# A change to a kernel

A Trainium2 kernel in raw Bass. Each change is traced through the code before it is run; then its result is given, and at the end why.

## The inputs

The reference program's inputs, by name, type and shape:

~~~text
x: float32 [32, 64, 1024]
itok_B_0_15: int32 [32]
itok_B_0_2: int32 [32]
itok_B_3_7: int32 [32]
L0_cond_weights: float32 [16, 64, 64]
L1_cond_weights: float32 [16, 64, 64]
L2_cond_W: float32 [1024, 1024]
L2_cond_lora_A: float32 [5, 1024, 32]
L2_cond_lora_B_w: float32 [1024, 32]
L3_cond_weight: float32 [8, 1024, 1024]
~~~

## The kernel

This version passes the check below. Parts that the changes do not touch are left out, as marked.

~~~python
import contextlib
import itertools
import numpy as np
import concourse.bass as bass
from concourse import mybir
F32 = mybir.dt.float32
F32R = mybir.dt.float32r
I32 = mybir.dt.int32
ALU = mybir.AluOpType
ACT = mybir.ActivationFunctionType
AX = mybir.AxisListType
P = 128
B, T, D = 32, 64, 1024
NC_, NL, R, NA = 16, 5, 32, 8
KT = D // P
PAIRS = B // 2
CH = 4
CT = B * T // CH
CB = B // CH
CP = PAIRS // CH
ITEMS, OPERANDS = 16, 7
SLOTS = B // 2 + NA // 2
SURE = B // 2
ENDS = SURE - 1
LOOK = 2
RAW = 4
SEL = 4
RING = 12
UNIT = 2 * D
HALF = KT // 2
WARM, BRIDGE = 20, 6
BATCH0, BATCH1, SINGLE = (0, 5), (5, 5), (10, 1)
LOAD_A, LOAD_B = (11, 1), (12, 1)
THIS = (13, 4)
PLACE_A, PLACE_B, NEXT_A = (17, 2), (19, 2), (21, 2)
NEXT_B = PLACE_A
MORE = (23, 1)
END_AT = 6
WORD = 24
N_SLOTS, N_ACTIVE, ADAPTER = 0, 1, 2
HEAD = 16
PLACES = (PLACE_A, NEXT_A, PLACE_B)
AHEAD = {PLACE_A: 0, NEXT_A: 1, PLACE_B: 2}
C_E, C_B, C_TRI, C_AHEAD, C_PUT, C_SLOT = 0, NA, NA + B, NA + 2 * B, NA + 2 * B + 3, NA + 2 * B + 6
C_SIZE = C_SLOT + 3
def constants():
    consts = np.zeros((B, C_SIZE), np.float32)
    consts[:, C_E:C_E + NA] = np.arange(NA)
    consts[:, C_B:C_B + B] = np.arange(B)
    consts[:, C_TRI:C_TRI + B] = np.tril(np.ones((B, B)), -1)
    consts[:, C_AHEAD:C_AHEAD + 3] = [AHEAD[f] for f in PLACES]
    consts[:, C_PUT:C_PUT + 3] = [-2.0 ** f[0] for f in PLACES]
    consts[:, C_SLOT] = np.arange(B)
    consts[:, C_SLOT + 1] = 2 * np.arange(B)
    consts[:, C_SLOT + 2] = 2 * np.arange(B) + 1
    eye = np.concatenate([np.eye(P), np.concatenate([np.eye(T)] * 2)], axis=1).astype(np.float32)
    return consts, eye
def build(nc, xt, indices, w0t, w1, wt, lora_a, lora_b, w3t, plan_c, eye_c, out):
    at = [1152]
    def sb(name, shape, dtype, offset=None):
        size = 4 * int(np.prod(shape[1:]))
        if offset is None:
            offset = at[0]
            at[0] += (size + 31) // 32 * 32
        return nc.alloc_sbuf_tensor_at(name, shape, dtype, offset=offset)
    xT = sb("xT", [P, KT, B * T], F32)
    aT_at = at[0]
    aT = sb("aT", [P, 2, KT, CT], F32R)
    ring_at = at[0]
    ring = sb("ring", [P, RING * UNIT], F32R)
    raw = sb("raw", [P, RAW, D], F32)
    stage_at = at[0]
    stage = sb("stage", [P, 2, D], F32)
    st_at = at[0]
    st = sb("st", [P, 2, 2, P], F32R)
    eye = sb("eye", [P, P + T], F32)
    plan = sb("plan", [1, HEAD + SLOTS], I32)
    toks = sb("toks", [1, 3, B], I32)
    cells_at = at[0]
    cells = sb("cells", [B, 800], F32)
    last_mix = sb("last_mix", [P, P], F32, offset=cells_at)
    last_row = sb("last_row", [P, D], F32, offset=aT_at + 4 * KT * CT)
    asked = sb("asked", [B, B], I32)
    mix_tab = stage[:, 0, :]
    w1_s, w0_s = stage[:, 1, 0:D // 2], stage[:, 1, D // 2:D]
    w0_twice = mix_tab.rearrange("p (c h n) -> p c h n", h=2, n=T)
    b_split = sb("b_split", [P, D], F32R, offset=stage_at + 4 * D)
    low = sb("low", [P, CT], F32, offset=st_at)
    a_tab = sb("a_tab", [P, NL, KT, 2, R], F32R, offset=aT_at)
    a_sel = sb("a_sel", [P, SEL, KT, 2, 2, R], F32R, offset=aT_at + 4 * NL * KT * 2 * R)
    b_at = aT_at + 4 * (NL * KT * 2 * R + SEL * KT * 4 * R)
    b_diff = sb("b_diff", [P, CT], F32R, offset=b_at)
    low_split = sb("low_split", [P, 2, CT], F32R, offset=b_at + 4 * CT)
    assert b_at + 4 * 3 * CT <= ring_at
    tiles_of = lambda half: slice(HALF, KT) if half == 1 else slice(0, HALF)
    cols_of = lambda half: slice(D // 2, D) if half == 1 else slice(0, D // 2)
    chunk = lambda c: slice(CT * c, CT * (c + 1))
    four = lambda ap: ap.rearrange("p (k n) -> p k n", k=HALF)
    ring_f = sb("ring_f", [P, RING * UNIT], F32, offset=ring_at)
    def out_block(half, c):
        return xT[:, tiles_of(half), chunk(c)]
# ... lines 102 to 106 left out
    both_of = lambda q: ring[:, 2 * UNIT * q:2 * UNIT * (q + 1)].rearrange("p (t k n) -> p t k n", t=2, k=HALF)
    kw = four(raw[:, 0:2, :].rearrange("p a n -> p (a n)"))
    stg = four(raw[:, 2:4, :].rearrange("p a n -> p (a n)"))
    b_raw = raw[:, 0, :]
    b_less = raw[:, 1, 0:CT]
    a_raw = raw[:, 2:4, :].rearrange("p a n -> p (a n)")[:, 0:NL * KT * R]
    w1t, w2t, keep, b11 = out_block(2, 2), out_block(2, 3), out_block(1, 3), out_block(1, 2)
    def unit(g, part):
        return ring[:, g * UNIT + part * D:g * UNIT + (part + 1) * D]
    ps = [nc.alloc_psum_tensor(f"ps{i}", [P, 2, 512], F32) for i in range(4)]
    ps_low = ps[2]
    l2_banks = [ps[i][:, j, :] for i in (0, 1, 3) for j in range(2)]
    NB = len(l2_banks)
    FINAL = ("c11", "c21", "c12")
    def ps_l2(phase, j, o):
        return l2_banks[(HALF * (2 * phase + j) + o) % NB]
    def acc(i):
        return ps[(1, 3)[i % 2]]
    mixed_ps = [ps[0], ps[2]]
    END_COLS = (slice(0, 512), slice(512, 768), slice(768, D))
    def end_acc(p, part):
        return (acc(p)[:, 0, :], acc(1 - p)[:, 1, 0:256], acc(p)[:, 1, 256:512])[part]
    def end_ps(p, part):
        return (acc(1 - p)[:, 0, :], acc(p)[:, 0, 0:256], acc(1 - p)[:, 1, 0:256])[part]
    events = []
    low_events = lambda c: [("low", c, n) for n in range(CP)]
    events += [("P1", 0, o) for o in range(HALF)] + [("P1", 1, 0), ("P1", 1, 1)] + low_events(0)
    events += [("C11", 0, o) for o in range(HALF)] + [("P1", 1, 2), ("P1", 1, 3)] + low_events(1)
    events += [("C11", 1, o) for o in range(HALF)]
    for j in range(2):
        events += [(name, j, o) for name in ("P6", "P7", "C21") for o in range(HALF)]
    for j in range(2):
        events += low_events(2 + j)
        events += [(name, j, o) for name in ("C22", "C12") for o in range(HALF)]
    at_event = {e: n + 1 for n, e in enumerate(events)}
    x_last = [("low", 0, 3), ("low", 1, 3), ("C11", 0, 3), ("C11", 1, 3), ("P6", 0, 3), ("P7", 0, 3), ("C21", 0, 3),
              ("P6", 1, 3), ("P7", 1, 3), ("C21", 1, 3), ("C22", 0, 1), ("low", 2, 3), ("C12", 0, 3),
              ("C22", 1, 1), ("low", 3, 3), ("C12", 1, 3)]
    w_last = [("P1", 1, 3), ("C11", 1, 3), ("P6", 1, 3), ("P7", 1, 3), ("C21", 1, 3), ("C22", 1, 1), ("C12", 1, 3)]
    w_before = lambda w: max(v for v in range(w) if w_slot(v) == w_slot(w))
    IN_STG = ("a", "B12_0", "B12_1", "B11_1", "B11_0 again", "B22_0", "B11_1 again", "B22_1")
    in_stg = lambda name: 16 * (IN_STG.index(name) + 1)
    sem = {}
    def s(name):
        if name not in sem:
            sem[name] = nc.alloc_semaphore(name)
        return sem[name]
    def wait_l2(eng, event):
        eng.wait_ge(s("l2"), at_event[event])
    def x3_split(slot, k, start, n):
        at_slot = 2 * P * (slot % 2) + start
        return aT[:, 0, k, at_slot:at_slot + n]
    def r_tile(h):
        return aT[:, 1, 2 * h:2 * h + 2, :].rearrange("p k n -> p (k n)")
    tab = aT[:, 1, HALF:KT, :].rearrange("p k (c n) -> p (k c) n", n=P)
    def in_two(ap):
        return ap.rearrange("p (q n) -> p q n", q=2)
    def adapter_raw(t):
        return in_two(raw[:, t % RAW, :])
    def adapter_loaded(t, n):
        return s(f"raw{t % RAW}"), n * 32 + 16 * (t // RAW + 1)
    def low_parts_of(part):
        return ps_low[:, :, :].rearrange("p a (j t n) -> p (a j) t n", t=2, n=P)[:, :, part, :]
    def of_batch(ap, h):
        return ap.rearrange("p (j h n) -> p j h n", h=2, n=T)[:, :, h, :]
    def slot_word(eng, slot):
        return eng.value_load(plan[0:1, HEAD + slot:HEAD + slot + 1], min_val=0, max_val=2 ** WORD - 1)
    def get(word, field):
        return (word >> field[0]) & (2 ** field[1] - 1)
    def batches(word):
        return [get(word, BATCH0), get(word, BATCH1)]
    def ring_place(eng, word, field):
        return nc.s_assert_within(eng.snap(get(word, field) * (HALF * UNIT)), 0, (RING - HALF) * UNIT)
    def head(eng, i, lo, hi):
        return eng.value_load(plan[0:1, i:i + 1], min_val=lo, max_val=hi)
    BEFORE3, WBASE = HALF, HALF * OPERANDS
    def stored(slot):
        return s(f"stored{slot % 2}"), 32 * (slot // 2 + 1)
    def end_slot(eng, n_slots):
        more = eng.snap(n_slots & (SURE - 1))
        m = within(eng, more + ENDS, ENDS, SLOTS - 1)
        half = within(eng, ((more + 1) >> 1) + ENDS // 2, ENDS // 2, (SLOTS - 1) // 2)
        return m, half, *(eng.value_load(plan[0:1, bass.ds(m + (HEAD - back), 1)], min_val=0, max_val=2 ** WORD - 1)
                          for back in range(2))
    def within(eng, value, lo, hi):
        return nc.s_assert_within(eng.snap(value), lo, hi)
    def out_part(row, part, rows=slice(0, T)):
        return out[bass.ds(row, 1), rows, END_COLS[part]].rearrange("a t d -> (a t) d")
    with nc.Block() as block:
        @block.sync
        def _(sp):
# ... lines 198 to 201 left out
            def load_x(n, half, c):
                if n >= 3:
                    wait_l2(sp, x_last[n - 3])
                sp.dma_start(raw_of(x_slot(n)), x_block(half, c)).then_inc(s(f"x_in{n}"), 16)
            def load_w(w, out_half, in_half):
                if w >= 3:
                    wait_l2(sp, w_last[w_before(w)])
                sp.dma_start(raw_of(w_slot(w)), w_block(out_half, in_half)).then_inc(s(f"w_in{w}"), 16)
            def load_stg(half, c):
                sp.dma_start(stg, x_block(half, c)).then_inc(s("stg"), 16)
            def load_kw(src):
                sp.dma_start(kw, src).then_inc(s("kw"), 16)
            def load_keep(c):
                sp.dma_start(keep, x_block(2, c)).then_inc(s("keep"), 16)
# ... lines 216 to 259 left out
            def load_adapter(n, t0):
                e = sp.value_load(plan[0:1, bass.ds(n + ADAPTER, 1)], min_val=0, max_val=NA - 1)
                for t in range(t0, t0 + HALF):
                    sp.wait_ge(s("w_lo"), n * KT + (t + WBASE - RAW + 1))
                    src = w3t[bass.ds(e, 1), t * P:(t + 1) * P, :].rearrange("a p (q n) -> p (a q) n", q=2)
                    sp.dma_start(adapter_raw(t), src).then_inc(s(f"raw{t % RAW}"), 16)
            def first_adapters(k, t0):
                e = head(sp, ADAPTER + k, 0, NA - 1)
                for t in range(t0, t0 + HALF):
                    if k == 0 and t < RAW:
                        sp.wait_ge(s("x_lo"), HALF * (14 if t < 2 else 16))
                    else:
                        sp.wait_ge(s("w_lo"), KT * k + t + WBASE - RAW + 1)
                    src = w3t[bass.ds(e, 1), t * P:(t + 1) * P, :].rearrange("a p (q n) -> p (a q) n", q=2)
                    sp.dma_start(adapter_raw(t), src).then_inc(s(f"raw{t % RAW}"), 16)
            def store(p, word, name):
                rows, single = batches(word), get(word, SINGLE)
                with sp.If(single < 1):
                    for h in range(2):
                        sp.dma_start(out[bass.ds(rows[h], 1), :, :].rearrange("a t d -> (a t) d"),
                                     stage[h * T:(h + 1) * T, p, :]).then_inc(s(name), 16)
                with sp.Else():
                    for t in range(0, T, T // 2):
                        sp.dma_start(out[bass.ds(rows[0], 1), t:t + T // 2, :].rearrange("a t d -> (a t) d"),
                                     stage[t:t + T // 2, p, :]).then_inc(s(name), 16)
            def store_last(p, rows, single):
                def store_cols(h, cols, name):
                    sp.dma_start(out[bass.ds(rows[h], 1), :, cols].rearrange("a t d -> (a t) d"),
                                 stage[h * T:(h + 1) * T, p, cols]).then_inc(s(name), 16)
                front = slice(0, END_COLS[2].start)
                sp.wait_ge(s("end_out"), 2)
                store_cols(0, front, "end")
                with sp.If(single < 1):
                    store_cols(1, front, "end_pair")
                    sp.wait_ge(s("end_out2"), 1)
                    store_cols(1, END_COLS[2], "end_pair")
                    sp.wait_ge(s("end_pair"), 32)
# ... lines 297 to 300 left out
            with sp.If(n_active > 1):
                first_adapters(1, 0)
            def step(i, earlier):
                word = slot_word(sp, i)
                with sp.If(get(word, LOAD_A) > 0):
                    load_adapter(sp.snap(get(word, THIS)), HALF)
                with sp.If(get(word, MORE) > 0):
                    load_adapter(sp.snap(get(word, THIS) + 1), 0)
                if i:
                    if i >= 3:
                        sp.wait_ge(*stored(i - 3))
                    sp.wait_ge(s("staged"), 2 * i)
                    store((i - 1) % 2, earlier, f"stored{(i - 1) % 2}")
                return word
# ... lines 315 to 324 left out
            def last(p):
                sp.wait_ge(s("end_sum"), 2)
                store(1 - p, ahead, "end_ahead")
                store_last(p, end_rows, get(end_word, SINGLE))
# ... lines 329 to 335 left out
        def _(pool):
# ... lines 337 to 340 left out
            def adapter_eyes(t0, n):
                for t in range(t0, t0 + HALF):
                    pool.wait_ge(*adapter_loaded(t, n))
                    q, col = divmod(P * t, D // 2)
                    dst = adapter_raw(t)[:, q, col:col + P]
                    pool.tensor_tensor(dst, dst, eye[:, 0:P], ALU.add).then_inc(s("a_eye"), 1)
            def slot_lo(i, word, tiles=(0, KT)):
                which = batches(word)
                ks = slice(*tiles)
                before_it = 2 * i + 2 if i else 2 * (tiles[0] // HALF)
                for h in range(2):
                    pool.wait_ge(s("s_hi"), before_it + h + 1)
                    pool.tensor_tensor(x3_split(i, ks, P + h * T, T), xT[:, ks, bass.ds(which[h] * T, T)],
                                       as_f32(x3_split(i, ks, h * T, T)), ALU.subtract).then_inc(s("s_lo"), 1)
# ... lines 355 to 371 left out
                def whole(rows, c, cols):
                    one = as_f32(tab[rows, bass.ds(c, 1), :]).rearrange("p c n -> p (c n)")
                    return pool.tensor_tensor(last_mix[rows, cols], one[:, 0:T], one[:, T:P], ALU.add)
# ... lines 375 to 382 left out
            def w_eyes(dst, name):
                for k in range(HALF):
                    v = dst[:, k, P * k:P * (k + 1)]
                    pool.tensor_tensor(v, v, eye[:, 0:P], ALU.add).then_inc(s(name), 1)
# ... lines 387 to 402 left out
            n_slots, n_active = head(pool, N_SLOTS, SURE, SLOTS), head(pool, N_ACTIVE, 1, NA)
            def step(i, earlier, word):
                following = slot_word(pool, i + 1)
                slot_lo(i + 1, following)
# ... lines 407 to 427 left out
        def _(act):
# ... lines 429 to 433 left out
            def w_hi(w, src, ks=slice(0, HALF)):
                act.activation(hi_of(w_slot(w))[:, ks, :], src[:, ks, :], ACT.Copy).then_inc(s("w_hi"), ks.stop - ks.start)
            def x_hi(n, src, ks=slice(0, HALF)):
                act.activation(hi_of(x_slot(n))[:, ks, :], src[:, ks, :], ACT.Copy).then_inc(s("x_hi"), ks.stop - ks.start)
            halves = (slice(0, 2), slice(2, HALF))
            def w_loaded(w):
                act.wait_ge(s(f"w_in{w}"), 16)
                for ks in halves:
                    w_hi(w, raw_of(w_slot(w)), ks)
            def x_loaded(n):
                act.wait_ge(s(f"x_in{n}"), 16)
                for ks in halves:
                    x_hi(n, raw_of(x_slot(n)), ks)
            def x_from(n, src, name, value):
                act.wait_ge(s(name), value)
                if src is not None:
                    wait_l2(act, x_last[n - 3])
                for ks in halves:
                    x_hi(n, raw_of(x_slot(n)) if src is None else src, ks)
            def select(pair):
                if pair >= SEL:
                    wait_l2(act, ("low", (pair - SEL) // CP, (pair - SEL) % CP))
                for h in range(2):
                    b = 2 * pair + h
                    l = act.value_load(toks[0:1, 1, b:b + 1], min_val=0, max_val=NL - 1)
                    act.activation(a_sel[:, pair % SEL, :, h, :, :].rearrange("p k t r -> p k (t r)"),
                                   as_f32(a_tab[:, bass.ds(l, 1), :, :, :].rearrange("p l k t r -> p (l k) (t r)")),
                                   ACT.Copy).then_inc(s("a_sel"), 1)
            def low_out(c):
                j = c % 2
                wait_l2(act, ("low", c, CP - 1))
                act.activation(low[:, :].rearrange("p (j n) -> p j n", n=P), low_parts_of(1), ACT.Copy).then_inc(s("low_cols"), 1)
                act.wait_ge(s("low_sum"), c + 1)
                if c >= 2:
                    wait_l2(act, ("C21", j, HALF - 1))
                for h, src, dst, n in ((0, 0, 0, 2), (1, 2, 2, 1), (1, 2, 0, 2), (0, 0, 3, 1), (1, 2, 3, 1)):
                    act.activation(of_batch(low_split[R * dst:R * (dst + n), j, :], h),
                                   of_batch(low[R * src:R * (src + n), :], h), ACT.Copy).then_inc(s("low_hi"), 1)
            def copy_out(event, phase, j, dst, name, os=range(HALF)):
                for o in os:
                    wait_l2(act, (event, j, o))
                    act.activation(dst[:, o, :], ps_l2(phase, j, o), ACT.Copy).then_inc(s(name), 1)
# ... lines 476 to 479 left out
            def c21(j, os=range(HALF)):
                act.wait_ge(s("seed"), HALF * (j + 1))
                copy_out("C21", 1, j, out_block(2, j), "c21", os)
            def seed(j, os):
                for o in os:
                    n = HALF * (2 + j) + o - NB
                    act.wait_ge(s("t1"), HALF * j + o + 1)
                    act.wait_ge(s(FINAL[n // KT]), n % KT + 1)
                    act.activation(ps_l2(1, j, o), out_block(2, j)[:, o, :], ACT.Copy).then_inc(s("seed"), 1)
            def w_from(w, src, name, value):
                act.wait_ge(s(name), value)
                if w >= 3 and src is not None:
                    wait_l2(act, w_last[w_before(w)])
                for ks in halves:
                    w_hi(w, raw_of(w_slot(w)) if src is None else src, ks)
# ... lines 495 to 571 left out
            def adapter_hi(t, dst, count8):
                act.wait_ge(s("a_eye"), count8 + (t + 1))
                act.activation(dst, adapter_raw(t), ACT.Copy).then_inc(s("w_hi"), 1)
            wait_l2(act, ("C22", 1, 1))
            for t in range(HALF):
                adapter_hi(t, in_two(unit(KT + t, 0)), 0)
            def slot_hi(i, word, tiles=(0, KT)):
                which = batches(word)
                ks = slice(*tiles)
                if i:
                    act.wait_ge(s("steps"), BEFORE3 + KT * (i - 1))
                for h in range(2):
                    act.activation(x3_split(i, ks, h * T, T), xT[:, ks, bass.ds(which[h] * T, T)], ACT.Copy).then_inc(s("s_hi"), 1)
            def rows_hi(p):
                for h in range(2):
                    own = slice(h * T, (h + 1) * T)
                    act.activation(r_tile(h)[own, :], acc(p)[own, :, :].rearrange("p a n -> p (a n)"), ACT.Copy)\
                       .then_inc(s("r_hi"), 1)
            def mixed_cols(p, word):
                single = get(word, SINGLE)
                with act.If(single < 1):
                    for h in range(2):
                        own, other = slice(h * T, (h + 1) * T), slice((1 - h) * T, (2 - h) * T)
                        act.activation(stage[own, p, :], mixed_ps[h][other, :, :].rearrange("p a n -> p (a n)"), ACT.Copy)\
                           .then_inc(s("cols"), 1)
                with act.Else():
                    for n in range(2):
                        act.activation(stage[0:T, p, 512 * n:512 * (n + 1)], mixed_ps[0][T:P, n, :], ACT.Copy)\
                           .then_inc(s("cols"), 1)
# ... lines 601 to 613 left out
            n_slots = head(act, N_SLOTS, SURE, SLOTS)
            def adapter_part(i, word, flag, place, tiles):
                with act.If(get(word, flag) > 0):
                    count8 = act.snap(get(word, THIS) * KT)
                    off = ring_place(act, word, place)
                    for t in range(*tiles):
                        done = KT * (i - 1) + t + HALF + 1 if t < HALF else KT * i + t - HALF + 1
                        act.wait_ge(s("steps"), BEFORE3 + done)
                        adapter_hi(t, in_two(ring[:, bass.ds(off + t % HALF * UNIT, D)]), count8)
            def step(i, earlier, word):
                following = slot_word(act, i + 1)
                if i:
# ... lines 626 to 630 left out
                if i == 1:
                    adapter_part(0, earlier, LOAD_A, NEXT_A, (0, HALF))
                    adapter_part(0, earlier, LOAD_B, NEXT_B, (HALF, KT))
                if i:
                    adapter_part(i, word, LOAD_A, NEXT_A, (0, HALF))
                    adapter_part(i, word, LOAD_B, NEXT_B, (HALF, KT))
                    act.wait_ge(s("mixed"), i)
                    if i >= 3:
                        act.wait_ge(*stored(i - 3))
                    mixed_cols((i - 1) % 2, earlier)
                return word, following
            def last_rows(p, part):
                act.wait_ge(s("end_left"), part + 1)
                act.activation(last_row[:, END_COLS[part]], end_acc(p, part), ACT.Copy).then_inc(s("end_rows"), 1)
            def last(p):
                act.wait_ge(s("steps"), end_steps)
                act.wait_ge(s("mixed"), end_mixed - 1)
                rows_hi(1 - p)
                act.wait_ge(s("mixed"), end_mixed)
                last_rows(p, 0)
                act.wait_ge(s(f"stored{1 - p}"), end_stored + 32 * (p - 1))
                mixed_cols(1 - p, ahead)
                last_rows(p, 1)
                last_rows(p, 2)
                act.wait_ge(s(f"stored{p}"), end_stored)
                act.wait_ge(s("end_mixed"), 3)
                act.activation(stage[:, p, END_COLS[2]], end_ps(p, 2), ACT.Copy).then_inc(s("end_out2"), 1)
                act.wait_ge(s("end_out2"), 1)
                act.dma_start(out_part(end_row, 2), stage[0:T, p, END_COLS[2]]).then_inc(s("end"), 16)
            earlier = None
            for i in range(ENDS):
                earlier, word = step(i, earlier, word)
                if i == LOOK:
                    end_mixed, half, end_word, ahead = end_slot(act, n_slots)
                    odd, end_row = act.snap(end_mixed & 1), batches(end_word)[0]
                    end_steps = within(act, end_mixed * KT + BEFORE3, KT * ENDS, KT * SLOTS + BEFORE3)
                    end_stored = within(act, half * 32, 32 * (ENDS // 2), 16 * SLOTS)
            with contextlib.ExitStack() as nested:
                for i in range(ENDS, SLOTS - 1):
                    nested.enter_context(act.If(n_slots > i + 1))
                    earlier, word = step(i, earlier, word)
            with act.If(odd < 1):
                last(0)
            with act.Else():
                last(1)
        @block.vector
        def _(dve):
            as_f32 = lambda ap: ap.bitcast(F32)
            dve.wait_ge(s("eye"), 16)
            half = NC_ // 2
            dve.wait_ge(s("w1"), 16)
            v = w1_s.rearrange("p (c n) -> p c n", n=T)
            dve.tensor_tensor(v, v, eye[:, P:P + T].unsqueeze(1).to_broadcast([P, half, T]), ALU.add).then_inc(s("w01i"), 1)
            dve.wait_ge(s("w0"), 16)
            v = w0_s.rearrange("p (c n) -> p c n", n=T)
            for cs in (slice(0, half // 2), slice(half // 2, half)):
                dve.tensor_tensor(w0_twice[:, cs], v[:, cs].unsqueeze(2).to_broadcast([P, half // 2, 2, T]),
                                  eye[:, P:P + T].unsqueeze(1).unsqueeze(1).to_broadcast([P, half // 2, 2, T]), ALU.add)\
                   .then_inc(s("w01i"), 1)
            def w_lo(w, src, ks=slice(0, HALF)):
                dve.wait_ge(s("w_hi"), HALF * w + ks.stop)
                q = w_slot(w)
                dve.tensor_tensor(lo_of(q)[:, ks, :], src[:, ks, :], as_f32(hi_of(q)[:, ks, :]), ALU.subtract)\
                   .then_inc(s("w_lo"), ks.stop - ks.start)
            def x_lo(n, src=None, ks=slice(0, HALF)):
                dve.wait_ge(s("x_hi"), HALF * n + ks.stop)
                q = x_slot(n)
                src = raw_of(q) if src is None else src
                dve.tensor_tensor(lo_of(q)[:, ks, :], src[:, ks, :], as_f32(hi_of(q)[:, ks, :]), ALU.subtract)\
                   .then_inc(s("x_lo"), ks.stop - ks.start)
            halves = (slice(0, 2), slice(2, HALF))
            def w_los(w, src):
                for ks in halves:
                    w_lo(w, src, ks)
            def x_los(n, src=None):
                for ks in halves:
                    x_lo(n, src, ks)
            def t3(j):
                dve.wait_ge(s("keep"), 16 * (j + 1))
                dve.wait_ge(s("stg"), in_stg(f"B12_{j}"))
                dve.tensor_tensor(keep, keep, stg, ALU.subtract).then_inc(s("T3"), 1)
            def t2(j):
                dve.wait_ge(s("T3"), j + 1)
                if j == 0:
                    dve.wait_ge(s("b11"), 16)
                else:
                    dve.wait_ge(s("stg"), in_stg("B11_1"))
                dve.tensor_tensor(stg, stg if j else b11, keep, ALU.add).then_inc(s("T2"), 1)
            def t4(j):
                n = 6 + 3 * j
                dve.wait_ge(s(f"x_in{n}"), 16)
                dve.wait_ge(s("T2"), j + 1)
                v = raw_of(x_slot(n))
                dve.tensor_tensor(v, v, stg, ALU.subtract).then_inc(s("T4"), 1)
            def t1(j):
                dve.wait_ge(s("stg"), in_stg(f"B11_{j} again"))
                if j == 0:
                    dve.wait_ge(s("x_in10"), 16)
                    v = raw_of(x_slot(10))
                else:
                    dve.wait_ge(s("kw"), 48)
                    v = kw
                dve.tensor_tensor(v, v, stg, ALU.subtract).then_inc(s("T1"), 1)
            def s2():
                dve.wait_ge(s("w1t"), 16)
                dve.wait_ge(s("w2t"), 16)
                dve.wait_ge(s("kw"), 32)
                dve.tensor_tensor(kw, kw, w1t, ALU.add).then_inc(s("S2"), 1)
                dve.wait_ge(s("S2"), 1)
                dve.tensor_tensor(kw, kw, w2t, ALU.subtract).then_inc(s("S2"), 1)
            def s3():
                dve.wait_ge(s("S2"), 2)
                dve.tensor_tensor(w2t, w2t, w1t, ALU.subtract).then_inc(s("S3"), 1)
            def s1():
                dve.wait_ge(s("w_in5"), 16)
                v = raw_of(w_slot(5))
                dve.tensor_tensor(v, v, kw, ALU.add).then_inc(s("S1"), 1)
            def s4():
                dve.wait_ge(s("w_in6"), 16)
                v = raw_of(w_slot(6))
                dve.tensor_tensor(v, v, kw, ALU.subtract).then_inc(s("S4"), 1)
            def add_out(event, phase, j, src, dst, name, os=range(HALF)):
                for o in os:
                    wait_l2(dve, (event, j, o))
                    dve.tensor_tensor(dst[:, o, :], ps_l2(phase, j, o), src[:, o, :], ALU.add).then_inc(s(name), 1)
            c22 = lambda j: add_out("C22", 2, j, out_block(2, j + 2), out_block(2, j + 2), "c22")
            c12 = lambda j: add_out("C12", 2, j, out_block(1, j + 2), out_block(1, j + 2), "c12")
            def low_sum(c):
                v = low[:, :].rearrange("p (j n) -> p j n", n=P)
                dve.wait_ge(s("low_cols"), c + 1)
                dve.tensor_tensor(v, low_parts_of(0), v, ALU.add).then_inc(s("low_sum"), 1)
            def low_lows(c):
                for h, src in ((0, 0), (1, 2)):
                    dve.wait_ge(s("low_hi"), 5 * c + h + 1)
                    rows = slice(R * src, R * (src + 1))
                    dve.tensor_tensor(of_batch(low_split[2 * R:3 * R, c % 2, :], h), of_batch(low[rows, :], h),
                                      as_f32(of_batch(low_split[rows, c % 2, :], h)), ALU.subtract).then_inc(s("low_lo"), 1)
            def low_parts(c):
                low_sum(c)
                low_lows(c)
            def plan_steps():
                used, done = [C_SIZE], [0]
                def cell(*shape):
                    n = int(np.prod(shape))
                    used[0] += n
                    assert used[0] <= 800
                    ap = cells[:, used[0] - n:used[0]]
                    return ap if len(shape) == 1 else ap.rearrange("p (n m) -> p n m", m=shape[1])
                def after():
                    dve.wait_ge(s("chain"), done[0])
                    done[0] += 1
                def tt(dst, a, b, op):
                    after()
                    dve.tensor_tensor(dst, a, b, op).then_inc(s("chain"), 1)
                def ts(dst, a, k1, op1, k2=None, op2=None):
                    after()
                    dve.tensor_scalar(dst, a, k1, k2, *((op1,) if op2 is None else (op1, op2))).then_inc(s("chain"), 1)
                def stt(dst, a, k, b, op1, op2):
                    after()
                    dve.scalar_tensor_tensor(dst, a, k, b, op1, op2).then_inc(s("chain"), 1)
                def total(dst, src):
                    after()
                    dve.reduce_sum(dst, src, AX.X).then_inc(s("chain"), 1)
                def copy(dst, src):
                    after()
                    dve.tensor_copy(dst, src).then_inc(s("chain"), 1)
                def turned(dst, src):
                    after()
                    dve.transpose(dst, src).then_inc(s("chain"), 1)
                def rows(ap, n):
                    return ap.unsqueeze(1).to_broadcast([B, n, ap.shape[1]])
                def cols(ap, m):
                    return ap.unsqueeze(2).to_broadcast([B, ap.shape[1], m])
# ... lines 804 to 901 left out
            def take(n=None):
                for _ in itertools.islice(making, n):
                    pass
            making = plan_steps()
            def diagonal(k):
                dve.wait_ge(s(f"w_in0_{k}"), 16)
                d = raw_of(w_slot(0))[:, k, P * k:P * (k + 1)]
                dve.tensor_tensor(d, d, eye[:, 0:P], ALU.add).then_inc(s("A11"), 1)
# ... lines 910 to 986 left out
            c22(1)
            def adapter_lo(tiles, n, unit_of):
                for t in range(*tiles):
                    dve.wait_ge(s("w_hi"), n * KT + (WBASE + t + 1))
                    dve.tensor_tensor(in_two(unit_of(t, 1)), adapter_raw(t), as_f32(in_two(unit_of(t, 0))), ALU.subtract)\
                       .then_inc(s("w_lo"), 1)
            adapter_lo((0, HALF), 0, lambda t, part: unit(KT + t, part))
            c12(1)
# ... lines 995 to 999 left out
            def rows_lo(p, r_hi):
                for h in range(2):
                    own, other = slice(h * T, (h + 1) * T), slice((1 - h) * T, (2 - h) * T)
                    dve.wait_ge(s("r_hi"), r_hi + h + 1)
                    dve.tensor_tensor(r_tile(h)[other, :], acc(p)[own, :, :].rearrange("p a n -> p (a n)"),
                                      as_f32(r_tile(h)[own, :]), ALU.subtract).then_inc(s("r_lo"), 1)
            def mixed_sum(p, word, cols, name):
                single = get(word, SINGLE)
                with dve.If(single < 1):
                    for h in range(2):
                        own = slice(h * T, (h + 1) * T)
                        dve.wait_ge(s("cols"), cols + h + 1)
                        dst = stage[own, p, :]
                        dve.tensor_tensor(dst, mixed_ps[h][own, :, :].rearrange("p a n -> p (a n)"), dst, ALU.add)\
                           .then_inc(s(name), 1)
                with dve.Else():
                    for n in range(2):
                        dve.wait_ge(s("cols"), cols + n + 1)
                        dst = stage[0:T, p, 512 * n:512 * (n + 1)]
                        dve.tensor_tensor(dst, mixed_ps[0][0:T, n, :], dst, ALU.add).then_inc(s(name), 1)
            def adapter_part(word, flag, place, tiles):
                with dve.If(get(word, flag) > 0):
                    n = dve.snap(get(word, THIS))
                    off = ring_place(dve, word, place)
                    adapter_lo(tiles, n, lambda t, part: ring[:, bass.ds(off + t % HALF * UNIT + part * D, D)])
            def step(i, earlier, word):
                following = slot_word(dve, i + 1)
                if i:
                    rows_lo((i - 1) % 2, 2 * (i - 1))
                if i == 1:
                    adapter_part(earlier, LOAD_A, NEXT_A, (0, HALF))
                    adapter_part(earlier, LOAD_B, NEXT_B, (HALF, KT))
                if i:
                    adapter_part(word, LOAD_A, NEXT_A, (0, HALF))
                    adapter_part(word, LOAD_B, NEXT_B, (HALF, KT))
                    mixed_sum((i - 1) % 2, earlier, 2 * (i - 1), "staged")
                return word, following
            def last(p):
                rows_lo(1 - p, two_ahead)
                mixed_sum(1 - p, ahead, two_ahead, "end_sum")
                dve.wait_ge(s(f"stored{p}"), end_stored)
                for part in range(2):
                    dve.wait_ge(s("end_mixed"), part + 1)
                    dve.tensor_copy(stage[:, p, END_COLS[part]], end_ps(p, part)).then_inc(s("end_out"), 1)
            earlier, word = None, slot_word(dve, 0)
            for i in range(ENDS):
                earlier, word = step(i, earlier, word)
                if i == LOOK:
                    m, half, _, ahead = end_slot(dve, n_slots)
                    odd, two_ahead = dve.snap(m & 1), within(dve, m * 2 - 2, 2 * ENDS - 2, 2 * SLOTS)
                    end_stored = within(dve, half * 32, 32 * (ENDS // 2), 16 * SLOTS)
            with contextlib.ExitStack() as nested:
                for i in range(ENDS, SLOTS - 1):
                    nested.enter_context(dve.If(n_slots > i + 1))
                    earlier, word = step(i, earlier, word)
            with dve.If(odd < 1):
                last(0)
# ... lines 1057 to 1059 left out
        def _(pe):
            pe.wait_ge(s("zeroed"), 1)
            def warm(n, dst):
                for i in range(n):
                    pe.matmul(dst, st[:, 0, 0, :], st[:, 0, :, :], start=True, stop=True)
            warm(WARM, ps[3][:, 0, 0:2 * P])
            for c in range(NC_ // 2):
                pe.wait_ge(s("w01i"), 2 if c < NC_ // 4 else 3)
                for g in range(2):
                    rows = slice(g * T, (g + 1) * T)
# ... lines 1070 to 1073 left out
            def place_free(phase, j, o):
                n = HALF * (2 * phase + j) + o - NB
                if n >= 0:
                    pe.wait_ge(s(FINAL[n // KT]), n % KT + 1)
            def main(w, n, dst, o, start, stop, ks=range(HALF)):
                whole_wait = o == 0
                qw, qx = w_slot(w), x_slot(n)
                for k in ks:
                    if whole_wait:
                        pe.wait_ge(s("w_lo"), HALF * w + (k // 2 + 1) * 2)
                        pe.wait_ge(s("x_lo"), HALF * n + (k // 2 + 1) * 2)
                    cs = slice(P * o, P * (o + 1))
# ... lines 1086 to 1090 left out
            def product(w, n, phase, j, start, stop, ready, os=range(HALF)):
                for o in os:
                    if start:
                        place_free(phase, j, o)
                    else:
                        pe.wait_ge(s(ready), HALF * j + o + 1)
                    main(w, n, ps_l2(phase, j, o), o, start, stop).then_inc(s("l2"), 1)
            def low_rank(c, upper, lower):
# ... lines 1099 to 1103 left out
                for j in range(CP):
                    pair = CP * c + j
                    pe.wait_ge(s("a_sel" if c else "a_sel0"), 2 * (pair + 1 - (CP if c else 0)))
                    for k in range(KT):
                        x = both_of(x_slot(upper if k >= HALF else lower))
# ... lines 1109 to 1112 left out
            def low_ready(c):
                pe.wait_ge(s("low_lo"), 2 * (c + 1))
                pe.wait_ge(s("low_hi"), 5 * (c + 1))
                if c in (0, 2):
                    pe.wait_ge(s("b_split"), 4 if c else 3)
            def delta(lhs, col, j, dst, stop=True):
                return pe.matmul(dst, lhs[:, col:col + P], low_split[:, j, :], start=False, stop=stop, skip_group_check=True)
            def delta1(j, phase, o):
                return delta(b_split, D // 2 + P * o, j, ps_l2(phase, j, o)).then_inc(s("l2"), 1)
            def delta2(j, phase, o, stop=True):
                return delta(b_split, P * o, j, ps_l2(phase, j, o), stop).then_inc(s("l2"), 1)
            w, x = (hi_of(w_slot(0)), lo_of(w_slot(0))), (hi_of(x_slot(0)), lo_of(x_slot(0)))
            for k in range(HALF):
                for a, b in ((0, 0), (0, 1), (1, 0)):
# ... lines 1127 to 1135 left out
                    else:
                        pe.wait_ge(s("w_lo"), k + 1)
                    for o in (1, 2, 3, 0) if high and k == 0 else range(HALF):
                        if high and k == 0 and o == 0:
# ... lines 1140 to 1164 left out
            for j in range(2):
# ... lines 1166 to 1178 left out
                for o in range(HALF):
                    pe.wait_ge(s("c22"), HALF * j + o + 1)
                    last = main(6, 12 + 3 * j, ps_l2(2, j, o), o, False, False)
                    if j == 1:
                        last.then_inc(s("steps"), 1)
                    delta(b_diff, P * o, j, ps_l2(2, j, o)).then_inc(s("l2"), 1)
            def slot_record(i):
                return record(slot_word(pe, i))
            def record(word):
                return (pe.snap(get(word, THIS) * KT), [ring_place(pe, word, f) for f in (PLACE_A, PLACE_B)],
                        get(word, SINGLE))
            def products(i, mine, passes, tiles):
                count8, offs, _ = mine
                for k in range(*tiles):
                    if i == 0 and k == HALF:
                        pe.wait_ge(s("s_lo"), 4)
                    pe.wait_ge(s("w_lo"), count8 + (k + 1 + WBASE - KT))
                    off = offs[k // HALF] + (k % HALF) * UNIT
                    for j, (start, part) in enumerate(passes):
                        for n in range(2):
                            last = pe.matmul(acc(i)[:, n, :], x3_split(i, k, start, P),
                                             ring[:, bass.ds(off + (part * D + n * 512), 512)],
                                             start=(k == 0 and j == 0),
                                             stop=(k == KT - 1 and j == len(passes) - 1))
                    last.then_inc(s("steps"), 1)
            PAIR, ALONE = ((0, 0), (0, 1), (P, 0)), ((T, 0), (T, 1))
            def slot_part(i, mine, tiles):
                with pe.If(mine[2] < 1):
                    products(i, mine, PAIR, tiles)
                with pe.Else():
                    products(i, mine, ALONE, tiles)
            def mix(p, single):
                def mixed(h, dst, start, stop):
                    for n in range(2):
                        last = pe.matmul(dst[:, n, :], st[:, p, h, :], r_tile(h)[:, 512 * n:512 * (n + 1)],
                                         start=start, stop=stop)
                    return last
                with pe.If(single < 1):
                    mixed(0, mixed_ps[0], True, True)
                    mixed(1, mixed_ps[1], True, True).then_inc(s("mixed"), 1)
                with pe.Else():
                    mixed(0, mixed_ps[0], True, False)
                    mixed(1, mixed_ps[0], False, True).then_inc(s("mixed"), 1)
            def mix_last(p, part):
                pe.wait_ge(s("end_st"), 3)
                pe.wait_ge(s("end_rows"), part + 1)
                pe.matmul(end_ps(p, part), last_mix[:, :], last_row[:, END_COLS[part]], start=True, stop=True)\
                  .then_inc(s("end_mixed"), 1)
            def slot_ready(i):
                pe.wait_ge(s("s_lo"), 2 * i + 4 if i else 2)
                if i < 2:
                    pe.wait_ge(s("c12"), HALF + 2 * (i + 1))
                if i >= 2:
                    pe.wait_ge(s("r_lo"), 2 * (i - 1))
            def look():
                more = pe.snap(n_slots & (SURE - 1))
                m = within(pe, more + ENDS, ENDS, SLOTS - 1)
                looked.extend((pe.snap(m & 1), within(pe, m * 2, 2 * ENDS, 2 * SLOTS), within(pe, m * 4, 4 * ENDS, 4 * SLOTS)))
                yield
                for back in range(3):
                    word = pe.value_load(plan[0:1, bass.ds(m + (HEAD - back), 1)], min_val=0, max_val=2 ** WORD - 1)
                    yield
                    looked.append(record(word) if back < 2 else get(word, SINGLE))
                    yield
            def slot_head(i, mine):
                if i >= LOOK:
                    next(looking, None)
                slot_ready(i)
                slot_part(i, mine, (0, HALF))
                following = slot_record(i + 1) if i < SLOTS - 2 else None
                return following
            def slot_tail(i, earlier, mine):
                if i:
                    pe.wait_ge(s("st"), 4 * i)
                    pe.wait_ge(s("r_lo"), 2 * i)
                    if i > 1:
                        pe.wait_ge(s("staged"), 2 * (i - 1))
                    else:
                        pe.wait_ge(s("low_sum"), CH)
                    mix((i - 1) % 2, earlier)
                slot_part(i, mine, (HALF, KT))
            def end_products(p, passes, part, tiles=(0, KT)):
                count8, offs, _ = end_record
                cols = END_COLS[part]
                for k in range(*tiles):
                    if part == 0:
                        pe.wait_ge(s("w_lo"), count8 + (k + 1 + WBASE - KT))
                    off = offs[k // HALF] + (k % HALF) * UNIT
                    for j, (start, split) in enumerate(passes):
                        last = pe.matmul(end_acc(p, part), x3_split(p, k, start, P),
                                         ring[:, bass.ds(off + (split * D + cols.start), cols.stop - cols.start)],
                                         start=(k == 0 and j == 0), stop=(k == KT - 1 and j == len(passes) - 1))
                if tiles[1] == KT:
                    last.then_inc(s("end_left"), 1)
            def last_slot(p):
                def columns(passes):
                    end_products(p, passes, 0)
                    pe.wait_ge(s("st"), end_st)
                    pe.wait_ge(s("r_lo"), end_r_lo)
                    pe.wait_ge(s("staged"), end_r_lo - 2)
                    mix(1 - p, ahead_record[2])
                    end_products(p, passes, 1)
                    mix_last(p, 0)
                    end_products(p, passes, 2, (0, END_AT))
                    mix_last(p, 1)
                    end_products(p, passes, 2, (END_AT, KT))
                pe.wait_ge(s("st"), end_st - 4)
                pe.wait_ge(s("r_lo"), end_r_lo - 2)
                pe.wait_ge(s("staged"), end_r_lo - 4)
                mix(p, two_ahead)
                slot_part(3 - p, ahead_record, (HALF, KT))
                pe.wait_ge(s("s_lo"), end_r_lo + 4)
                with pe.If(end_record[2] < 1):
                    columns(PAIR)
                with pe.Else():
                    columns(ALONE)
                warm(BRIDGE, acc(1 - p)[:, 1, 256:512])
                mix_last(p, 2)
            pe.wait_ge(s("plan"), 1)
            n_slots = head(pe, N_SLOTS, SURE, SLOTS)
            looked, looking, single, mine = [], look(), None, slot_record(0)
            for i in range(ENDS - 1):
                following = slot_head(i, mine)
                slot_tail(i, single, mine)
                single, mine = mine[2], following
            following = slot_head(ENDS - 1, mine)
            odd, end_r_lo, end_st, end_record, ahead_record, two_ahead = looked
            with contextlib.ExitStack() as nested:
                for i in range(ENDS - 1, SLOTS - 2):
                    nested.enter_context(pe.If(n_slots > i + 2))
                    slot_tail(i, single, mine)
                    single, mine = mine[2], following
                    following = slot_head(i + 1, mine)
            with pe.If(odd < 1):
                last_slot(0)
            with pe.Else():
                last_slot(1)
_OUT = (B, T, D)
def kernel(x, itok_B_0_15, itok_B_0_2, itok_B_3_7, L0_cond_weights, L1_cond_weights, L2_cond_W,
# ... lines 1318 to 1338 left out
    args = {n: nc.dram_tensor(n, a.shape, mybir.dt.from_np(a.dtype), kind="ExternalInput").ap() for n, a in arrays.items()}
    args["out"] = nc.dram_tensor("out", _OUT, F32, kind="ExternalOutput").ap()
# ... lines 1341 to 1343 left out
~~~

## The check

Each version is built for the chip and then run in the instruction-level simulator with its race detector on. The run must end, and the outputs must be finite and agree with the reference within bounds. A version can fail by a data race, a semaphore race, a deadlock, NaN or inf, wrong values, a read of memory that it has not written, or a refusal by the build. The simulator fills memory that was never written with NaN and refuses most reads of bytes that still belong to an earlier tile.

## Change 1, to the kernel above

~~~diff
--- before.py
+++ after.py
@@ -79,7 +79,7 @@
     cells_at = at[0]
     cells = sb("cells", [B, 800], F32)
     last_mix = sb("last_mix", [P, P], F32, offset=cells_at)
-    last_row = sb("last_row", [P, D], F32, offset=aT_at + 4 * KT * CT)
+    last_row = raw[:, 0, :]
     asked = sb("asked", [B, B], I32)
     mix_tab = stage[:, 0, :]
     w1_s, w0_s = stage[:, 1, 0:D // 2], stage[:, 1, D // 2:D]
@@ -125,9 +125,9 @@
     mixed_ps = [ps[0], ps[2]]
     END_COLS = (slice(0, 512), slice(512, 768), slice(768, D))
     def end_acc(p, part):
-        return (acc(p)[:, 0, :], acc(1 - p)[:, 1, 0:256], acc(p)[:, 1, 256:512])[part]
+        return (acc(p)[:, 0, :], acc(p)[:, 1, 0:256], acc(1 - p)[:, 1, 256:512])[part]
     def end_ps(p, part):
-        return (acc(1 - p)[:, 0, :], acc(p)[:, 0, 0:256], acc(1 - p)[:, 1, 0:256])[part]
+        return (acc(1 - p)[:, 0, :], acc(p)[:, 0, 0:256], acc(p)[:, 1, 0:256])[part]
     events = []
     low_events = lambda c: [("low", c, n) for n in range(CP)]
     events += [("P1", 0, o) for o in range(HALF)] + [("P1", 1, 0), ("P1", 1, 1)] + low_events(0)
@@ -646,11 +646,12 @@
                 act.wait_ge(s("steps"), end_steps)
                 act.wait_ge(s("mixed"), end_mixed - 1)
                 rows_hi(1 - p)
+                act.wait_ge(s("w_lo"), end_adapter)
+                last_rows(p, 0)
+                last_rows(p, 1)
                 act.wait_ge(s("mixed"), end_mixed)
-                last_rows(p, 0)
                 act.wait_ge(s(f"stored{1 - p}"), end_stored + 32 * (p - 1))
                 mixed_cols(1 - p, ahead)
-                last_rows(p, 1)
                 last_rows(p, 2)
                 act.wait_ge(s(f"stored{p}"), end_stored)
                 act.wait_ge(s("end_mixed"), 3)
@@ -665,6 +666,7 @@
                     odd, end_row = act.snap(end_mixed & 1), batches(end_word)[0]
                     end_steps = within(act, end_mixed * KT + BEFORE3, KT * ENDS, KT * SLOTS + BEFORE3)
                     end_stored = within(act, half * 32, 32 * (ENDS // 2), 16 * SLOTS)
+                    end_adapter = within(act, get(end_word, THIS) * KT + WBASE, WBASE, WBASE + NA * KT)
             with contextlib.ExitStack() as nested:
                 for i in range(ENDS, SLOTS - 1):
                     nested.enter_context(act.If(n_slots > i + 1))
@@ -1029,13 +1031,18 @@
                 if i == 1:
                     adapter_part(earlier, LOAD_A, NEXT_A, (0, HALF))
                     adapter_part(earlier, LOAD_B, NEXT_B, (HALF, KT))
+                if i > 1:
+                    left_over(earlier)
                 if i:
                     adapter_part(word, LOAD_A, NEXT_A, (0, HALF))
-                    adapter_part(word, LOAD_B, NEXT_B, (HALF, KT))
+                    adapter_part(word, LOAD_B, NEXT_B, (HALF, KT - 1))
                     mixed_sum((i - 1) % 2, earlier, 2 * (i - 1), "staged")
                 return word, following
+            def left_over(word):
+                adapter_part(word, LOAD_B, NEXT_B, (KT - 1, KT))
             def last(p):
                 rows_lo(1 - p, two_ahead)
+                left_over(ahead)
                 mixed_sum(1 - p, ahead, two_ahead, "end_sum")
                 dve.wait_ge(s(f"stored{p}"), end_stored)
                 for part in range(2):
@@ -1202,11 +1209,13 @@
                                              stop=(k == KT - 1 and j == len(passes) - 1))
                     last.then_inc(s("steps"), 1)
             PAIR, ALONE = ((0, 0), (0, 1), (P, 0)), ((T, 0), (T, 1))
-            def slot_part(i, mine, tiles):
+            def slot_part(i, mine, second):
+                def tiles(front):
+                    return (front, KT) if second else (0, front)
                 with pe.If(mine[2] < 1):
-                    products(i, mine, PAIR, tiles)
+                    products(i, mine, PAIR, tiles(HALF))
                 with pe.Else():
-                    products(i, mine, ALONE, tiles)
+                    products(i, mine, ALONE, tiles(HALF + 1))
             def mix(p, single):
                 def mixed(h, dst, start, stop):
                     for n in range(2):
@@ -1244,7 +1253,7 @@
                 if i >= LOOK:
                     next(looking, None)
                 slot_ready(i)
-                slot_part(i, mine, (0, HALF))
+                slot_part(i, mine, False)
                 following = slot_record(i + 1) if i < SLOTS - 2 else None
                 return following
             def slot_tail(i, earlier, mine):
@@ -1256,7 +1265,7 @@
                     else:
                         pe.wait_ge(s("low_sum"), CH)
                     mix((i - 1) % 2, earlier)
-                slot_part(i, mine, (HALF, KT))
+                slot_part(i, mine, True)
             def end_products(p, passes, part, tiles=(0, KT)):
                 count8, offs, _ = end_record
                 cols = END_COLS[part]
@@ -1273,11 +1282,11 @@
             def last_slot(p):
                 def columns(passes):
                     end_products(p, passes, 0)
+                    end_products(p, passes, 1)
                     pe.wait_ge(s("st"), end_st)
                     pe.wait_ge(s("r_lo"), end_r_lo)
                     pe.wait_ge(s("staged"), end_r_lo - 2)
                     mix(1 - p, ahead_record[2])
-                    end_products(p, passes, 1)
                     mix_last(p, 0)
                     end_products(p, passes, 2, (0, END_AT))
                     mix_last(p, 1)
@@ -1286,13 +1295,13 @@
                 pe.wait_ge(s("r_lo"), end_r_lo - 2)
                 pe.wait_ge(s("staged"), end_r_lo - 4)
                 mix(p, two_ahead)
-                slot_part(3 - p, ahead_record, (HALF, KT))
+                slot_part(3 - p, ahead_record, True)
                 pe.wait_ge(s("s_lo"), end_r_lo + 4)
                 with pe.If(end_record[2] < 1):
                     columns(PAIR)
                 with pe.Else():
                     columns(ALONE)
-                warm(BRIDGE, acc(1 - p)[:, 1, 256:512])
+                warm(BRIDGE, acc(1 - p)[:, 1, 0:256])
                 mix_last(p, 2)
             pe.wait_ge(s("plan"), 1)
             n_slots = head(pe, N_SLOTS, SURE, SLOTS)
~~~

### Trace

1. Hunks in diff order.
 - `last_row` becomes `raw[:, 0, :]` instead of a tensor placed on `aT`'s bytes.
 - `end_acc`: part 1 goes to `acc(p)[:, 1, 0:256]`, part 2 to `acc(1 - p)[:, 1, 256:512]`. `end_ps`: part 2 goes to `acc(p)[:, 1, 0:256]`.
 - ScalarE `last`: new wait on `w_lo` for `end_adapter`; `last_rows` 0 and 1 move ahead of the `mixed` wait and `mixed_cols`.
 - ScalarE step LOOK: `end_adapter` is computed from `THIS`.
 - VectorE: tile 7 of each loaded adapter moves to `left_over`, run one step later.
 - TensorE `slot_part`: single slots now split at tile 5, pairs at 4. The three callers follow.
 - TensorE `columns`: part 1 products move ahead of the `st`, `r_lo`, `staged` waits and `mix`.
 - `warm(BRIDGE, ...)` moves to `acc(1 - p)[:, 1, 0:256]`.

2. `last_row` on `raw`. Buffer 0 holds adapter tiles 0 and 4. Are all its users done? WBASE = 4*7 = 28. Adapter n finishes its eight subtractions at `w_lo` = 8n + 36. `products` waits `count8 + (k + 1 + WBASE - KT)`, which at k = 7 is 8*THIS + 28, so a slot uses adapter THIS-1. `end_adapter` is 8*THIS + 28, the same number. Each subtraction waits `w_hi`, which waits `a_eye`, which waits the load. The DMA, GpSimd, ScalarE and VectorE accesses of buffer 0 are therefore all before the new write. With one adapter the value is 36; with eight it is 92, the bound WBASE + NA*KT. The shape [128, 1024] F32 matches the former one.

3. Is the deferred tile 7 done exactly once and in count order? Step 1 handles slot 0's word with `(HALF, KT)`, all four B tiles. It then handles slot 1's word with tiles 4..6. Step 2 calls `left_over(earlier)` with slot 1's word before slot 2's LOAD_A tiles. A middle step 8 does slot 7's tile before slot 8's first. With n_slots = 16, m = 15, the last step is 14 and `last` calls `left_over(ahead)`, slot 14's word. With 20, m = 19 and the last step is 18. Adapter n's 36th-type count thus precedes adapter n+1's first, so `w_lo` thresholds keep their meaning. `left_over` is defined before the loop calls it.

4. Can this deferral close a cycle? SP at step i with MORE waits, for t = 3, `w_lo >= (THIS+1)*8 + 28`, which now arrives in VectorE step i+1. That step first needs `rows_lo(i)`, hence `r_hi`, hence slot i's `steps`. Slot i uses adapter THIS-1, whose tile 7 came in VectorE step i at latest. SP holds back the load of tile 3 and `store(i-1)`; the store's completion is first wanted by ScalarE step i+2 (`stored(i - 3)` there is i-1). Slot i's `mix(i-1)` wants `staged` 2(i-1), from VectorE step i-1. No arrow returns to the held SP.

 The GpSimd and ScalarE ordering inside `step` is partly left out. The printed `slot_lo(i + 1, following)` leads GpSimd's step, and `slot_hi(i+1)` waits for slot i-1's eight products. A GpSimd wait on tiles released by slot i-1's rows comes after those products anyway; for the deferred tile the release comes behind slot i's rows, which need only what GpSimd issued before that wait. Nothing printed makes a loop.

5. Is the B destination still safe? Its hi write waits `steps` for product k = 3 of slot i (`KT * i + t - HALF + 1` = 8i + 4), and the later lo write waits that `w_hi`. The raw tile 7 source is reloaded only behind its own `w_lo`. The slot i+1 product k = 7 waits for the deferred count, after `mix(i)` except in the last slot, where parts 0 and 1 come before that `mix`; `rows_lo(i)` does not depend on k = 7 of slot i+1. Closed.

6. Single slots take k = 4 in the head. For slot 0 the line `if i == 0 and k == HALF` waits `s_lo` 4 inside the head; its tail had no intervening wait, so nothing changes. For slot 1 the adapter comes in VectorE step 1, after `rows_lo(0)`, which needs only slot 0. For slot 8, tile 4 comes in VectorE step 7 and its hi write waits product k = 0 of slot 7. No `mix(7)` is needed. The tail then runs 5..7, so tiles run once and `steps` still gains 8.

7. Last slot, m = 15, p = 1: acc(1) = ps[3], acc(0) = ps[1].
 - Parts 0 and 1 write ps[3] bank 0 and bank 1 cols 0:256. Slot 13's rows lived there; `r_lo >= end_r_lo - 2` = 28 covers them, since `rows_lo(13)` brings the count to 28.
 - Part 2 writes ps[1] bank 1 cols 256:512 after `r_lo >= 30`, when slot 14's rows have been read.
 - `mix_last` 0 writes ps[1] bank 0, free by the same wait.
 - `mix_last` 1 writes ps[3] bank 0 after `end_rows` 2, so ScalarE has read part 0.
 - `mix_last` 2 writes ps[3] bank 1 after `end_rows` 3, so part 1 has been read.
 VectorE reads ps[1] bank 0 while part 2 fills ps[1] bank 1: different banks.

8. ScalarE order in `last`: `rows_hi(1 - p)` runs before the `w_lo` wait, so VectorE's `rows_lo` and then `left_over(ahead)` can run. `end_left` 1 and 2 come from products that no longer need `mix`. TensorE then needs `staged` 28, supplied by step 14. No deadlock.

9. Now the bridge. `columns` ends with `end_products(p, passes, 2, (END_AT, KT))`, whose last matmul increments `end_left` to 3. The next TensorE instructions are `warm(BRIDGE, acc(1 - p)[:, 1, 0:256])`, six matmuls into ps[1] bank 1, columns 0:256, all 128 partitions, without a wait. On ScalarE, `last_rows(p, 2)` waits `end_left` 3 and reads `end_acc(p, 2)` = `acc(1 - p)[:, 1, 256:512]`: ps[1] bank 1, columns 256:512, all partitions. Does anything order them? `end_rows` 3 is awaited only by `mix_last(p, 2)`, which stands after `warm`. The read and the six writes are released at the same moment.

10. Are disjoint columns enough? The Trainium skill's PSUM page says two engines on one bank and quadrant collide even at disjoint columns, with no arbitration. The former code had part 2 in `acc(p)` bank 1 and the bridge in `acc(1 - p)` bank 1, two banks apart; the old part 1 in the bridge's bank was already copied, as `mix_last(p, 1)` waited `end_rows` 2. The swap of parts 1 and 2 moved the live accumulator into the bridge's bank, and only the columns were adjusted. `start=True` clears bits, not data, so the values themselves would stay right under a byte view.

11. Does p = 0 escape? There acc(1) bank 1 takes both; the same conflict. It also occurs for PAIR and ALONE, since `warm` stands after the If.

12. Weighing: adapter counts, the relocated `last_row`, the tile split and the wait graph hold on the printed lines. One unordered pair remains, the bridge matmuls against the ScalarE copy of part 2, on one bank and all quadrants on every plan. The forecast is a PSUM bank conflict reported as a race; the remaining doubt is whether the detector looks at banks or only at bytes.

Verdict before the run: it fails with a data race (chance of passing: 27 in 100).

### Result

The version failed with a data race.

~~~text
PsumBankConflict: PSUM bank conflict (core 0): Activation READ(ps3) and the earlier PE WRITE(ps3) both use PSUM bank 7, partitions 0-31, and nothing orders them: the earlier instruction is PE instruction #1740 and engine Activation is only synchronized with PE instructions through #1734.
Prior Instruction I-28906 :  PE Matmult out=[dt.float32@ps3_set+512:[[1024, 128], [1, 256]]] in=[dt.float32r@st_54_set:[[512, 128], [1, 256]], dt.float32r@st_54_set:[[512, 128], [1, 128]]] start_tensor_calc=True stop_tensor_calc=True tile_size=(128, 128) tile_position=(0, 0) 
Current Instruction I-10928 : ACT Activation wait:S[end_left]>=3 out=[dt.float32@raw_52_set+768:[[4096, 128], [1, 256]]] in=[dt.float32@ps3_set+768:[[1024, 128], [1, 256]], 0, 1, 0] func=ActivationFunctionType.Copy  update:S[end_rows]++1
~~~

## Trying a fix

Steps 9 to 11 found this: with p = 0, the write at ps3+512 is the last of six bridge matmuls (#1735 to #1740), and the read at ps3+768 waits only `end_left` 3, reaching #1734. The bridge needs a bank whose readers TensorE has already awaited.

~~~diff
--- before.py
+++ after.py
@@ -1302,5 +1302,5 @@
                 with pe.Else():
                     columns(ALONE)
-                warm(BRIDGE, acc(1 - p)[:, 1, 0:256])
+                warm(BRIDGE, acc(p)[:, 1, 0:256])
                 mix_last(p, 2)
             pe.wait_ge(s("plan"), 1)
~~~

The bridge now writes `end_ps(p, 2)`. Its old content, part 1, was copied before `end_rows` reached 2, which `mix_last(p, 1)` awaited. `mix_last(p, 2)` overwrites the place in queue order, and ScalarE reads it only after `end_mixed` 3. VectorE reads `acc(1 - p)` bank 0 and `acc(p)` bank 0, never this bank. No count or space changes. The remaining risk is a fault in the last copies or in another plan that this stop hid. Chance of passing: 88 in 100.

The patched version passed the check.

The run confirms that no unordered pair is left in this check; the patched version was not run on a chip. The patch cures the fault with no added wait and gives up nothing of the change. A wait for `end_rows` 3 before `warm` would also do, at the cost of the bridge's overlap with the copy.

"never this bank" holds only for VectorE's final copies: `rows_lo(p, ...)` read it earlier, ordered by `r_lo`.

## Why change 1 failed

The rule is in the message and in the Trainium skill's PSUM page: two engines collide on one bank and quadrant, even at disjoint columns.

Before the change, the bridge's bank had held part 1, whose copy `mix_last(p, 1)` had awaited, while part 2 stood in the other tensor.

A chip would be exposed too: by that page a collision raises an error and mostly gives the reader wrong data. Not run.

The trace in hindsight. The forecast was right. Step 9 decided it, by setting the unawaited bridge beside `last_rows(p, 2)`; step 10 supplied the bank rule, and step 11 covered p = 0. Step 10 has one false count: "two banks apart". With two banks per `ps` tensor, `ps[1]` bank 1 is bank 3 and `ps[3]` bank 1 is bank 7, so they are four apart; the argument stands. Step 1 is too wide in saying that tile 7 of each loaded adapter moves: a load under slot 0's word still runs `(HALF, KT)` in VectorE step 1, as step 3 has it. The result settles step 12's doubt: the detector goes by bank, since the two column ranges do not overlap. Step 4 leaned partly on left-out GpSimd and ScalarE lines. The patched version keeps the moved `last_row`, the deferred tile 7 and the 5/3 split of single slots, so none of these fails this check.

To carry over. When a change swaps which PSUM tensors hold live accumulators, recheck each filler matmul against the copy still pending in its target bank: different columns of one bank do not separate two engines in the same quadrant, and a wait placed after the filler does not order it.
